# A change to a kernel

A Trainium2 kernel in raw Bass. Each change is traced through the code before it is run; then its result is given, and at the end why.

## The inputs

From the reference program:

~~~python
kernel_name = 'mk_seq_postln_d1_jaxref_r8_99d7b2'
~~~

The reference program's inputs, by name, type and shape:

~~~text
L0_attn_x: float32 [32, 256, 128]
L0_attn_qkv_w: float32 [384, 128]
L0_attn_qkv_b: float32 [384]
L0_attn_proj_w: float32 [128, 128]
L0_attn_proj_b: float32 [128]
L0_ffn_ln1_w: float32 [128]
L0_ffn_c_attn_w: float32 [128, 384]
L0_ffn_c_proj_w: float32 [128, 128]
L0_ffn_ln2_w: float32 [128]
L0_ffn_router_w: float32 [128, 8]
L0_ffn_w1: float32 [128, 2048]
L0_ffn_w2: float32 [2048, 128]
~~~

## The kernel

This version passes the check below. Parts that the changes do not touch are left out, as marked.

~~~python
import numpy as np
import concourse.bass as bass
from concourse import mybir
from contextlib import ExitStack
C = 128
SEQ, T = 32, 256
H, HD = 16, 8
E, F = 8, 256
P = 128
QUADS, J = 4, 4
PAIR = 2 * T
PAIRS = SEQ * T // PAIR
TILES = PAIR // P
NF = E * F // P
DATA = 3 * 32
ROWS = DATA + H
MSCALE = 64.0
# ... lines 18 to 20 left out
SCALE = HD ** -0.5
class Ring:
    def __init__(self, slots, base):
        self.slots, self.base, self.used = slots, base, 0
    def next(self):
# ... lines 26 to 31 stand in the diff
    def __call__(self, per, k):
        return self.i * per + (self.off * per + k + 1)
    def raw(self, per, k):
# ... lines 35 to 83 stand in the diff
    ALU, ACT, AX = mybir.AluOpType, mybir.ActivationFunctionType, mybir.AxisListType
    x_v = x.rearrange("(n t p) c -> n p t c", t=TILES, p=P)
    out_v = out.rearrange("(n t p) c -> n p t c", t=TILES, p=P)
    ctx = ExitStack()
    with ctx:
        def sb(name, shape, dt=f32):
            return ctx.enter_context(nc.sbuf_tensor(name, shape, dt))
        def sem(name):
            return ctx.enter_context(nc.semaphore(name))
        hid = sb("hid", [P, NF, PAIR])
# ... lines 94 to 102 left out
        projs = {"A": sb("proj_as", [P, C]), "B": sb("proj_bs", [P, C])}
# ... lines 104 to 106 left out
        lnw = {"B": sb("ln1s", [P, 1]), "M": sb("ln2s", [P, 1])}
# ... lines 108 to 111 left out
        epsc = sb("epsc", [P, TILES])
        halfc = sb("halfc", [P, TILES])
        order = sb("order", [P, TILES, E])
        L = {}
        for s in "AB":
            L[s] = dict(
# ... lines 118 to 127 left out
                o=sb(f"o{s}", [P, TILES, C]),
                scratch=nc.dram_tensor(f"scratch{s}", [2, 2, P, PAIR], f16, kind="Internal").ap(),
            )
            L[s]["ot"] = L[s]["o"][:, :, :].rearrange("p t c -> p (t c)")
# ... lines 132 to 138 stand in the diff
        x12 = sb("x12", [P, TILES, C])
        zm = sb("zm", [P, TILES, C])
        xsm = sb("xsm", [P, 2, PAIR], f16)
        tmp = sb("tmp", [P, 2, 4, C])
# ... lines 143 to 147 left out
        mv = {k: sb(f"mv{k}", [P, TILES, 2]) for k in ("a", "b", "m", "o")}
        ve = {k: sb(f"ve{k}", [P, TILES]) for k in ("a", "b", "m", "o")}
        rstd = {k: sb(f"rstd{k}", [P, TILES]) for k in ("a", "b", "m", "o")}
        lg = sb("lg", [P, TILES, E])
# ... lines 152 to 161 left out
        gate = sb("gate", [P, TILES, E])
        d_ps = [ctx.enter_context(nc.psum_tensor(f"d_ps{i}", [P, 512], f32)) for i in range(2)]
        a_ps = [ctx.enter_context(nc.psum_tensor(f"a_ps{i}", [P, 1024], f32)) for i in range(2)]
        u_ps = {s: ctx.enter_context(nc.psum_tensor(f"u_ps{s}", [P, 2, T], f32)) for s in "AB"}
        loaded = sem("loaded")
        rows_set = sem("rows_set")
        wait_carried = sem("wait_carried")
        consts = sem("consts")
        zeroed = sem("zeroed")
        split_w = sem("split_w")
        d_full, d_free = sem("d_full"), sem("d_free")
        a_full, a_free = sem("a_full"), sem("a_free")
        counted = []
        def csem(name):
            counted.append(sem(name))
# ... lines 177 to 201 stand in the diff
        masked = csem("masked")
# ... lines 203 to 229 stand in the diff
            def end(self):
                for s, k in self.k.items():
# ... lines 232 to 240 stand in the diff
                if hi - lo == 1:
                    turn(lo)
# ... lines 243 to 250 stand in the diff
            for dst, src in ((wa_f, w_a), (bcol[:, :], b_cols), (wb_f, w_b),
                             (idf[:, :], ident), (ropes[:, :, :], rope), (bv[:, :], bv_row.partition_broadcast(P)),
                             (pb[:, :], pb_row.partition_broadcast(P)), (projs["A"][:, :], proj_a),
                             (masks[:, :], mask), (lnw["B"][:, :], ln1), (projs["B"][:, :], proj_b),
                             (lnw["M"][:, :], ln2), (rt_f, router), (w1_f, w1),
                             (w2s[:, :, :], w2)):
                sp.dma_start(dst, src).then_inc(loaded, 16)
# ... lines 258 to 274 stand in the diff
                    q_src, k_src = B["scratch"][0], B["scratch"][1]
                    for c, h in ((0, 0), (1, 0), (2, 1)):
                        sp.dma_start(B["qp"][32 * c:32 * c + 32, :, :],
                                     q_src[h].rearrange("(q r) n -> r q n", q=QUADS)).then_inc(Z["packed"], 16)
                    for c, h in ((0, 0), (1, 1), (2, 0)):
                        for j in range(J):
                            r = 32 * c + HD * j
                            sp.dma_start(B["kz"][r:r + HD, :, j, :],
# ... lines 283 to 289 stand in the diff
                    sp.wait_ge(out_done, t(1, 1))
                    sp.dma_start(out_v[t.index(), :, :, :], yout[:, :, :]).then_inc(out_stored, 16)
            for q in counted[0::4]:
                sp.sem_inc(q, 1)
            walk(sp, do)
            sp.wait_ge(out_stored, 1 + 16 * PAIRS)
        @block.gpsimd
        def _(pool):
            for q in counted[1::4]:
                pool.sem_inc(q, 1)
            pool.sem_inc(summed, 1)
            for s in "AB":
                pool.sem_inc(S[s]["pv_done"], 3)
            pool.memset(epsc[:, :], EPS).then_inc(consts, 1)
            pool.memset(halfc[:, :], -0.5).then_inc(consts, 1)
            for e in range(E):
                pool.memset(order[:, :, e:e + 1], float(E - e))
            pool.memset(L["A"]["v"][:, :, :, :], 0.0).then_inc(consts, 1)
            pool.memset(L["B"]["v"][:, :, :, :], 0.0).then_inc(consts, 1)
            pool.wait_ge(consts, 4)
            for s in "AB":
# ... lines 311 to 336 stand in the diff
                    rsqrt("b")
                if (s, step) == ("M", "ln"):
                    rsqrt("m")
# ... lines 340 to 351 stand in the diff
                                       base=0, channel_multiplier=-1).then_inc(masked, 1)
# ... lines 353 to 359 stand in the diff
                    tm = tmp[:, n % 2]
                    pool.tensor_tensor(part[:, :, :], tm[:, 0:2, :], tm[:, 2:4, :], ALU.add).then_inc(pool_link["M"], 1)
                    pool.wait_ge(pool_link["M"], now.link("M"))
                    pool.tensor_tensor(half[:, :], part[:, 0, :], part[:, 1, :], ALU.add).then_inc(pool_link["M"], 1)
# ... lines 364 to 377 stand in the diff
                    slot, count = now.a.next()
                    n = 8 * b + u
                    act.wait_ge(a_full, count)
                    act.wait_ge(Z["pv_done"], t(16, n))
                    if s == "B" and u % 2:
# ... lines 383 to 396 stand in the diff
                    act.wait_ge(gate_done, t(1, 0))
                    act.activation(ed[:, :], diff[:, :], ACT.Exp).then_inc(ed_done, 1)
                if step == "up":
                    c, = args
# ... lines 401 to 410 stand in the diff
            for q in counted[3::4]:
                pe.sem_inc(q, 1)
            pe.wait_ge(loaded, 16 * N_LOADS)
            pe.wait_ge(rows_set, 32)
            pe.wait_ge(consts, 7)
            pe.wait_ge(split_w, 8)
            def three(dst, wide, moving):
                for n, (a, b) in enumerate(((0, 0), (1, 0), (0, 1))):
                    last = pe.matmul(dst, wide(a), moving(b), start=n == 0, stop=n == 2)
                return last
            def turned(now, src):
                slot, count = now.d.next()
                pe.wait_ge(d_free, count)
# ... lines 424 to 431 stand in the diff
                        turned(now, xin)
                    else:
                        pe.wait_ge(z_done[s], t(1, 1))
# ... lines 435 to 441 stand in the diff
                        pe.wait_ge(d_free, count)
                        three(d_ps[slot][:, :], lambda a: w[:, a, g, :], lambda b: xs[:, b, :]).then_inc(d_full, 1)
                    slot, count = now.d.next()
                    pe.wait_ge(d_free, count)
# ... lines 446 to 449 left out
                if step == "max":
                    b, q = args
                    B = L[s]
                    if b == 0 and q == 0:
                        pe.wait_ge(S[s]["packed"], t(PACKS, PACKS))
                    for qt in range(2):
# ... lines 456 to 464 left out
                        for h in range(2):
                            slot, count = now.d.next()
                            pe.wait_ge(d_free, count)
                            last = pe.matmul(d_ps[slot][:, :], wide, B["kz"][0:DATA, q, 2 * h:2 * h + 2, b * T:(b + 1) * T],
                                             start=True, stop=s == "A")
                            if s == "B":
                                last = pe.matmul(d_ps[slot][:, :].rearrange("p (j n) -> p j n", j=2)[:, :, P:T], big[:, :],
                                                 masks[:, :].unsqueeze(1).to_broadcast([P, 2, P]), start=False, stop=True)
# ... lines 473 to 479 stand in the diff
                        last = pe.transpose(d_ps[slot][0:H, qt * P:(qt + 1) * P], L[s]["mx"][:, b, qt, :], idf[:, :])
                    last.then_inc(d_full, 1)
                if step == "exp":
                    b, u = args
                    B = L[s]
# ... lines 485 to 491 left out
                    for j in range(J):
                        last = pe.matmul(a_ps[slot][:, j * n:(j + 1) * n], B["kz"][0:ROWS, q, j, b * T + kt * P:b * T + (kt + 1) * P],
                                         B["qp"][0:ROWS, q, b * T + first:(b + 1) * T], start=True, stop=True)
                    last.then_inc(a_full, 1)
                if step == "pv":
                    b, u = args
# ... lines 498 to 505 stand in the diff
                    for j in range(J):
                        last = pe.matmul(u_ps[s][32 * j:32 * j + 32, q % 2, first:T], B["v"][:, 2 * b + kt, J * q + j, :],
                                         B["pt"][:, u % 4, j, first:T], start=kt == 0, stop=kt == 1)
                    last.then_inc(Z["pv_done"], 1)
                if step == "ut":
                    b, qt = args
                    pe.wait_ge(S[s]["u_done"], t(4, 2 * b + 2))
                    slot, count = now.d.next()
                    pe.wait_ge(d_free, count)
                    for q in range(QUADS):
# ... lines 516 to 525 stand in the diff
                        last = pe.matmul(d_ps[slot][:, i * P:(i + 1) * P], L[s]["ot"][:, i * P:(i + 1) * P], projs[s][:, :],
# ... lines 527 to 533 stand in the diff
                        last = three(d_ps[slot][:, i * E:(i + 1) * E], lambda a: xsm[:, a, i * P:(i + 1) * P], lambda b: rts[:, b, :])
                    last.then_inc(d_full, 1)
                if step == "up":
                    c, = args
                    slot, count = now.a.next()
                    pe.wait_ge(a_free, count)
                    for k in range(2):
                        f = 2 * c + k
                        last = three(a_ps[slot][:, k * PAIR:(k + 1) * PAIR], lambda a: w1s[:, a, f * P:(f + 1) * P], lambda b: xsm[:, b, :])
                    last.then_inc(a_full, 1)
# ... lines 544 to 550 stand in the diff
                        for k in range(2):
                            f = 2 * (4 * g + e) + k
                            last = pe.matmul(d_ps[slot][:, e * C:(e + 1) * C], hid[:, f, tile * P:(tile + 1) * P], w2s[:, f, :],
                                             start=k == 0, stop=k == 1)
                    last.then_inc(d_full, 1)
            walk(pe, do)
        @block.vector
        def _(dve):
# ... lines 559 to 563 left out
            for f, hl in ((wa_f, lambda h: wa[:, h, :, :]), (wb_f, lambda h: wb[:, h, :, :]),
# ... lines 565 to 568 left out
                dve.tensor_tensor(hl(1), f, hl(0), ALU.subtract).then_inc(split_w, 1)
                k += 1
            dve.wait_ge(consts, 7)
            def ring(now):
# ... lines 573 to 586 stand in the diff
                    last.then_inc(stats_done[k], 1)
                def normalised(k, dst, src, done):
                    dve.wait_ge(rstd_done[k], t(1, 1))
                    for i in range(TILES):
                        last = dve.tensor_scalar(dst[:, i, :], src[:, i, :], mv[k][:, i, 0:1], rstd[k][:, i:i + 1], ALU.subtract, ALU.mult)
                    last.then_inc(done, 1)
# ... lines 593 to 631 stand in the diff
                    v = L[s]["v"]
                    for i in range(TILES):
                        src = ps[:, i * P:(i + 1) * P].rearrange("p (h d) -> p h d", d=HD)
                        if s == "A":
# ... lines 636 to 644 stand in the diff
                    for qt in range(2):
                        if s == "B" and qt == 0:
                            ps = ring(now)
                            dve.tensor_reduce(mx[:, b, 0, J * q:J * q + J], ps[:, :].rearrange("p (j n) -> p j n", j=J), AX.X, ALU.max).then_inc(d_free, 1)
                            continue
                        for h in range(2):
# ... lines 651 to 744 stand in the diff
                    tile, g = args
                    n = 2 * tile + g
# ... lines 747 to 755 stand in the diff
                    normalised("o", yout, acc, out_done)
            walk(dve, do, DVE_LINKS)
_INS = ["x", "w_a", "b_cols", "bv_row", "proj_a", "pb_row", "ln1", "w_b", "proj_b", "ln2", "router", "w1", "w2",
# ... lines 759 to 798 left out
    args = [nc.dram_tensor(f"in_{k}", arrays[k].shape, mybir.dt.from_np(arrays[k].dtype), kind="ExternalInput").ap() for k in _INS]
# ... lines 800 to 803 left out
~~~

## The check

Each version is built for the chip and then run in the instruction-level simulator with its race detector on. The run must end, and the outputs must be finite and agree with the reference within bounds. A version can fail by a data race, a semaphore race, a deadlock, NaN or inf, wrong values, a read of memory that it has not written, or a refusal by the build. The simulator fills memory that was never written with NaN and refuses most reads of bytes that still belong to an earlier tile. The race detector takes semaphore waits and drains, with what follows from them, as order. Queue order serves between TensorE's matmuls and transposes, except in the row-tile case below; on another engine it does not order a compute instruction's write after an earlier compute instruction's read, whatever the distance. It also counts as data races, when nothing orders them, two engines on one PSUM bank and 32-partition quadrant, reads included; two matmuls from different row tiles of one tiling mode into one bank and quadrant; and two Pool instructions in which different Q7 cores both read or both write the same 16 partitions, the cores being counted from each operand's start partition. A wait on an engine's compute instruction covers its earlier compute instructions. Most reads of SBUF or PSUM bytes last written under another tensor's name are refused, padding included.

## Change 1, to the kernel above

~~~diff
--- before.py
+++ after.py
@@ -26,6 +26,8 @@
         i = self.used
         self.used += 1
         return i % self.slots, self.base + (i + 1)
+    def freed(self, i):
+        return self.base + (i + 3)
 class Turn:
     def __init__(self, i, off):
         self.i, self.off = i, off
@@ -35,49 +37,63 @@
         return self.i * per + (self.off * per + k)
     def index(self):
         return self.i + self.off if self.off else self.i
-def stage_steps():
-    def attention(s):
-        steps = []
-        def maxima(b):
-            return [(s, "max", b, q) for q in range(QUADS)] + [(s, "mt", b)]
-        def weights(b):
-            out = []
-            for u in range(8):
-                out.append((s, "exp", b, u))
-                if u >= 2:
-                    out.append((s, "pv", b, u - 2))
-                if u == 6:
-                    out.append((s, "uev", b, 0))
-            return out + [(s, "pv", b, 6), (s, "pv", b, 7), (s, "uev", b, 1), (s, "ut", b, 0), (s, "ut", b, 1)]
-        steps += maxima(0)
-        steps += merge([weights(0), maxima(1)])
-        steps += weights(1)
-        return steps + [(s, "ot"), (s, "proj")]
-    a = [("A", "in"), ("A", "qkv"), ("A", "pack")] + attention("A") + [("A", "ln")]
-    b = [("B", "ln"), ("B", "in"), ("B", "qkv"), ("B", "pack")] + attention("B")
-    m = [("M", "ln"), ("M", "in"), ("M", "logits"), ("M", "route1"), ("M", "e2"), ("M", "route2")]
-    m += [("M", "up", c) for c in range(NF // 2)]
-    m += [("M", "down", t, g) for t in range(TILES) for g in range(2)]
-    m += [("M", "out")]
-    return {"A": a, "B": b, "M": m}
-def merge(lists):
+def merge(*lists):
     keyed = []
     for n, steps in enumerate(lists):
         keyed += [((k + 0.5) / len(steps), n, k, s) for k, s in enumerate(steps)]
     return [x[3] for x in sorted(keyed, key=lambda x: x[:3])]
-D_UNITS = {"A": 46, "B": 36, "M": 10}
-PACKS = 16 * (3 + 3 * J)
-A_UNITS = {"A": 16, "B": 16, "M": 8}
+def turn_steps():
+    def maxima(s, b):
+        return [(s, "max", b, q) for q in range(QUADS)] + [(s, "mt", b)]
+    def weights(s, b):
+        out = []
+        for u in range(8):
+            out.append((s, "exp", b, u))
+            if u >= 2:
+                out.append((s, "pv", b, u - 2))
+            if u == 6:
+                out.append((s, "uev", b, 0))
+        return out + [(s, "pv", b, 6), (s, "pv", b, 7), (s, "uev", b, 1), (s, "ut", b, 0), (s, "ut", b, 1)]
+    down = [("M", "down", t, g) for t in range(TILES) for g in range(2)]
+    route = [("M", k) for k in ("ln", "in", "logits", "route1", "e2", "route2")]
+    up = [("M", "up", c) for c in range(NF // 2)]
+    before_b = [("B", k) for k in ("ln", "in", "qkv", "pack")]
+    return (
+        merge(route + up, maxima("A", 0) + maxima("A", 1), before_b)
+        + merge(weights("A", 0) + weights("A", 1), maxima("B", 0) + merge(weights("B", 0), maxima("B", 1)), down[:5])
+        + merge([("A", "ot"), ("A", "proj"), ("A", "ln"), ("A0", "in"), ("A0", "qkv"), ("A0", "pack")],
+                weights("B", 1), down[5:] + [("M", "out")])
+        + [("B", "ot"), ("B", "proj")]
+    )
+SECTIONS = [
+    (0, 1, {"A0": 0}),
+    (1, 2, {"A0": 0, "A": -1}),
+    (2, 3, {"A0": 0, "A": -1, "B": -2}),
+    (3, PAIRS, {"A0": 0, "A": -1, "B": -2, "M": -3}),
+    (PAIRS, PAIRS + 1, {"A": -1, "B": -2, "M": -3}),
+    (PAIRS + 1, PAIRS + 2, {"B": -2, "M": -3}),
+    (PAIRS + 2, PAIRS + 3, {"M": -3}),
+]
+def d_units(s, step, *args):
+    if step == "max":
+        return 4 if s == "A" else 3
+    if step == "qkv":
+        return 5 if s == "A0" else 3
+    return int(step in ("in", "mt", "ut", "ot", "proj", "logits", "down"))
+def a_units(s, step, *args):
+    return int(step in ("exp", "up"))
 def sections():
-    stages = stage_steps()
     out = []
     for lo, hi, offs in SECTIONS:
-        lists = [stages[s] for s in "MBA" if s in offs]
-        out.append((lo, hi, offs, interleave(lists)))
+        steps = [x for x in turn_steps() if x[0] in offs]
+        d_at, a_at, nd, na = {}, {}, 0, 0
+        for x in steps:
+            d_at[x], a_at[x] = nd, na
+            nd, na = nd + d_units(*x), na + a_units(*x)
+        assert nd % 2 == 0 and na % 2 == 0
+        out.append((lo, hi, offs, steps, d_at, a_at, nd, na))
     return out
-SECTIONS = [(0, PAIRS, {"A": 0, "B": 0, "M": 0})]
-def interleave(lists):
-    return [x for l in lists[::-1] for x in l]
+PACKS = 16 * (3 + 3 * J)
 def program(nc, x, w_a, b_cols, bv_row, proj_a, pb_row, ln1, w_b, proj_b, ln2, router, w1, w2,
             ident, rope, mask, ones_rows, out):
     f32, f16 = mybir.dt.float32, mybir.dt.float16
@@ -132,7 +148,8 @@
         xin = sb("xin", [P, TILES, C])
         xpb = sb("xpb", [P, TILES, C])
         rot = sb("rot", [P, 4, PAIR])
-        ya = sb("ya", [P, TILES, C])
+        ya = xpb
+        x1r = sb("x1r", [P, TILES, C])
         x1 = sb("x1", [P, TILES, C])
         zb = sb("zb", [P, TILES, C])
         x2 = sb("x2", [P, TILES, C])
@@ -177,25 +194,17 @@
             return counted[-1]
         x_loaded = csem("x_loaded")
         xpb_done = csem("xpb_done")
-        rot_done = csem("rot_done")
+        split_done = csem("split_done")
         out_stored = csem("out_stored")
         out_done = csem("out_done")
-        x1_done, x2_done = csem("x1_done"), csem("x2_done")
+        x1_done = csem("x1_done")
         S = {}
         for s in "AB":
             S[s] = {k: csem(f"{k}_{s}") for k in (
-                "xs_done",
-                "split_done",
                 "stored",
                 "packed",
-                "v_done",
-                "mx_done",
-                "mt_done",
-                "exp_done",
                 "pv_done",
                 "u_done",
-                "o_done",
-                "ot_done",
             )}
             S[s]["mrows"] = [csem(f"mrows{b}_{s}") for b in range(2)]
         x12_done = csem("x12_done")
@@ -203,27 +212,29 @@
         z_done = {s: csem(f"z_done{s}") for s in "BM"}
         stats_done = {k: csem(f"stats_done_{k}") for k in ("a", "b", "m", "o")}
         rstd_done = {k: csem(f"rstd_done_{k}") for k in ("a", "b", "m", "o")}
-        xsm_done = csem("xsm_done")
         diff_done, ed_done, gate_done = csem("diff_done"), csem("ed_done"), csem("gate_done")
-        hid_done = csem("hid_done")
-        gated = csem("gated")
         summed = csem("summed")
-        dve_link = {s: sem(f"dve_link_{s}") for s in "ABM"}
-        pool_link = {s: sem(f"pool_link_{s}") for s in "ABM"}
-        DVE_LINKS = {"A": 7, "B": 9, "M": 19}
-        POOL_LINKS = {"A": 5, "B": 1, "M": 18}
+        dve_link = {s: sem(f"dve_link_{s}") for s in ("A0", "A", "B", "M")}
+        pool_link = {s: sem(f"pool_link_{s}") for s in ("A0", "A", "B", "M")}
+        DVE_LINKS = {"A0": 1, "A": 5, "B": 9, "M": 18}
+        POOL_LINKS = {"A0": 4, "A": 1, "B": 1, "M": 18}
         N_LOADS = 15
         plan = sections()
         class Now:
-            def __init__(self, i, lo, offs, base, links=None):
+            def __init__(self, i, section, base, links):
+                lo, _, offs, _, self.d_at, self.a_at, nd, na = section
                 self.turn = {s: Turn(i, o) for s, o in offs.items()}
-                nd = sum(D_UNITS[s] for s in offs)
-                na = sum(A_UNITS[s] for s in offs)
-                if isinstance(i, int):
-                    self.d, self.a = Ring(2, base[0]), Ring(2, base[1])
-                else:
-                    self.d, self.a = Ring(2, i * nd + (base[0] - lo * nd)), Ring(2, i * na + (base[1] - lo * na))
+                self.d = Ring(2, (i - lo) * nd + base[0] if isinstance(i, int) else i * nd + (base[0] - lo * nd))
+                self.a = Ring(2, (i - lo) * na + base[1] if isinstance(i, int) else i * na + (base[1] - lo * na))
                 self.per, self.k = links, {s: 0 for s in offs}
+            def d_done(self, *step, unit=0):
+                return self.d.freed(self.d_at[step] + unit)
+            def a_done(self, *step):
+                return self.a.freed(self.a_at[step])
+            def d_before(self):
+                return self.d.base + 2
+            def a_before(self):
+                return self.a.base + 2
             def link(self, s):
                 self.k[s] += 1
                 return self.turn[s].raw(self.per[s], self.k[s])
@@ -232,9 +243,10 @@
                     assert self.per is None or k == self.per[s], (s, k, self.per[s])
         def walk(eng, do, links=None):
             base = [0, 0]
-            for lo, hi, offs, steps in plan:
+            for section in plan:
+                lo, hi, _, steps, _, _, nd, na = section
                 def turn(i):
-                    now = Now(i, lo, offs, tuple(base), links)
+                    now = Now(i, section, tuple(base), links)
                     for step in steps:
                         do(now, *step)
                     now.end()
@@ -243,8 +255,8 @@
                 else:
                     with eng.Fori(lo, hi) as i:
                         turn(i)
-                base[0] += (hi - lo) * sum(D_UNITS[s] for s in offs)
-                base[1] += (hi - lo) * sum(A_UNITS[s] for s in offs)
+                base[0] += (hi - lo) * nd
+                base[1] += (hi - lo) * na
         block = ctx.enter_context(nc.Block())
         @block.sync
         def _(sp):
@@ -258,17 +270,21 @@
             sp.wait_ge(zeroed, 2)
             for s in "AB":
                 sp.dma_start(L[s]["kz"][DATA:ROWS, :, :, :], ones_rows).then_inc(rows_set, 16)
-            def do(now, s, step, *args):
-                t = now.turn[s]
-                if (s, step) == ("A", "in"):
-                    sp.wait_ge(S["A"]["xs_done"], t(1, 0))
+            def do(now, stage, step, *args):
+                t = now.turn[stage]
+                s = "A" if stage == "A0" else stage
+                if stage == "A0" and step == "in":
+                    sp.wait_ge(d_free, now.d_before())
                     sp.wait_ge(xpb_done, t(1, 0))
                     sp.dma_start(xin[:, :, :], x_v[t.index(), :, :, :]).then_inc(x_loaded, 16)
                 if step == "pack":
                     B, Z = L[s], S[s]
                     sp.wait_ge(Z["packed"], t(PACKS, 0))
                     for w in range(2):
-                        sp.wait_ge(Z["split_done"], t(2, w + 1))
+                        if s == "A":
+                            sp.wait_ge(split_done, t(2, w + 1))
+                        else:
+                            sp.wait_ge(d_free, now.d_done("B", "qkv", unit=w))
                         sp.dma_start(B["scratch"][w].rearrange("h p n -> p h n"), B["qs"][:, w, :, :]).then_inc(Z["stored"], 16)
                     sp.wait_ge(Z["pv_done"], t(16, 3))
                     sp.wait_ge(Z["stored"], t(32, 32))
@@ -283,7 +299,7 @@
                                          k_src[h].rearrange("(q j d) n -> j d q n", q=QUADS, j=J)[j]).then_inc(Z["packed"], 16)
                 if step == "mt":
                     b, = args
-                    sp.wait_ge(S[s]["mt_done"], t(2, b + 1))
+                    sp.wait_ge(d_free, now.d_done(s, "mt", b))
                     for q in range(QUADS):
                         sp.dma_start(L[s]["qp"][DATA:ROWS, q, b * T:(b + 1) * T], L[s]["mt"][:, b, :]).then_inc(S[s]["mrows"][b], 16)
                 if step == "out":
@@ -311,26 +327,27 @@
                 pool.memset(L[s]["v"][:, :, :, HD:HD + 1], 1.0).then_inc(consts, 1)
             pool.wait_ge(loaded, 16 * N_LOADS)
             pool.tensor_scalar(big[:, :], idf[:, :], DIAG, 0.0, ALU.mult, ALU.add).then_inc(consts, 1)
-            def do(now, s, step, *args):
-                t = now.turn[s]
+            def do(now, stage, step, *args):
+                t = now.turn[stage]
+                s = "A" if stage == "A0" else stage
                 def rsqrt(k, per_pair_credit=True):
                     pool.wait_ge(stats_done[k], t(1, 1))
-                    pool.tensor_tensor(ve[k][:, :], mv[k][:, :, 1], epsc[:, :], ALU.add).then_inc(pool_link[s], 1)
-                    pool.wait_ge(pool_link[s], now.link(s))
+                    pool.tensor_tensor(ve[k][:, :], mv[k][:, :, 1], epsc[:, :], ALU.add).then_inc(pool_link[stage], 1)
+                    pool.wait_ge(pool_link[stage], now.link(stage))
                     pool.tensor_tensor(rstd[k][:, :], ve[k][:, :], halfc[:, :], ALU.pow).then_inc(rstd_done[k], 1)
-                if (s, step) == ("A", "in"):
+                if stage == "A0" and step == "in":
                     pool.wait_ge(x_loaded, t(16, 16))
                     pool.wait_ge(x1_done, t(1, 0))
                     pool.tensor_tensor(xpb[:, :, :], xin[:, :, :], pb[:, :].unsqueeze(1).to_broadcast([P, TILES, C]), ALU.add).then_inc(xpb_done, 1)
-                if (s, step) == ("A", "qkv"):
+                if stage == "A0" and step == "qkv":
                     for w in range(2):
-                        pool.wait_ge(rot_done, t(4, 2 * w + 2))
+                        pool.wait_ge(d_free, now.d_done("A0", "qkv", unit=2 * w + 1))
                         pool.wait_ge(S["A"]["stored"], t(32, 0))
-                        pool.tensor_tensor(L["A"]["qs"][:, w, 0, :], rot[:, 2 * w, :], rot[:, 2 * w + 1, :], ALU.add).then_inc(pool_link["A"], 1)
-                        pool.wait_ge(pool_link["A"], now.link("A"))
-                        pool.tensor_tensor(rot[:, 2 * w, :], rot[:, 2 * w, :], rot[:, 2 * w + 1, :], ALU.add).then_inc(pool_link["A"], 1)
-                        pool.wait_ge(pool_link["A"], now.link("A"))
-                        pool.tensor_tensor(L["A"]["qs"][:, w, 1, :], rot[:, 2 * w, :], L["A"]["qs"][:, w, 0, :], ALU.subtract).then_inc(S["A"]["split_done"], 1)
+                        pool.tensor_tensor(L["A"]["qs"][:, w, 0, :], rot[:, 2 * w, :], rot[:, 2 * w + 1, :], ALU.add).then_inc(pool_link["A0"], 1)
+                        pool.wait_ge(pool_link["A0"], now.link("A0"))
+                        pool.tensor_tensor(rot[:, 2 * w, :], rot[:, 2 * w, :], rot[:, 2 * w + 1, :], ALU.add).then_inc(pool_link["A0"], 1)
+                        pool.wait_ge(pool_link["A0"], now.link("A0"))
+                        pool.tensor_tensor(L["A"]["qs"][:, w, 1, :], rot[:, 2 * w, :], L["A"]["qs"][:, w, 0, :], ALU.subtract).then_inc(split_done, 1)
                 if (s, step) == ("A", "ln"):
                     rsqrt("a")
                 if (s, step) == ("B", "ln"):
@@ -340,12 +357,12 @@
                 if (s, step) == ("M", "out"):
                     rsqrt("o")
                 if (s, step) == ("B", "proj"):
-                    pool.wait_ge(x2_done, t(1, 1))
-                    pool.tensor_tensor(x12[:, :, :], x2[:, :, :], x1[:, :, :], ALU.add).then_inc(x12_done, 1)
+                    pool.wait_ge(d_free, now.d_done("B", "proj"))
+                    pool.tensor_tensor(x12[:, :, :], x2[:, :, :], x1r[:, :, :], ALU.add).then_inc(x12_done, 1)
                 if (s, step) == ("B", "exp"):
                     b, u = args
                     kt = u % 2
-                    pool.wait_ge(S["B"]["exp_done"], t(16, 8 * b + u + 1))
+                    pool.wait_ge(a_free, now.a_done("B", "exp", b, u))
                     pool.sem_inc(wait_carried, 1)
                     v = L["B"]["pt"][:, u % 4, :, kt * P:(kt + 1) * P]
                     pool.affine_select(out=v, in_=v, pattern=[[0, J], [1, P]], compare_op=ALU.is_ge, fill=0.0,
@@ -353,7 +370,7 @@
                 if (s, step) == ("M", "down"):
                     tile, g = args
                     n = 2 * tile + g
-                    pool.wait_ge(gated, t(8, n + 1))
+                    pool.wait_ge(d_free, now.d_done("M", "down", tile, g))
                     if n == 0:
                         pool.wait_ge(out_done, t(1, 0))
                         pool.wait_ge(x12_done, t(1, 1))
@@ -364,14 +381,15 @@
                     pool.wait_ge(pool_link["M"], now.link("M"))
                     pool.tensor_tensor(acc[:, tile, :], half[:, :], x12[:, tile, :] if g == 0 else acc[:, tile, :], ALU.add).then_inc(summed, 1)
                     pool.wait_ge(summed, t(8, n + 2))
-            walk(pool, do, {"A": POOL_LINKS["A"], "B": POOL_LINKS["B"], "M": POOL_LINKS["M"]})
+            walk(pool, do, POOL_LINKS)
         @block.scalar
         def _(act):
             for q in counted[2::4]:
                 act.sem_inc(q, 1)
             act.sem_inc(a_free, 2)
-            def do(now, s, step, *args):
-                t = now.turn[s]
+            def do(now, stage, step, *args):
+                t = now.turn[stage]
+                s = "A" if stage == "A0" else stage
                 if step == "exp":
                     b, u = args
                     B, Z = L[s], S[s]
@@ -383,14 +401,12 @@
                         dst, src = B["pt"][:, u % 4, :, P:T], a_ps[slot][:, 0:J * P].rearrange("p (j n) -> p j n", j=J)
                     else:
                         dst, src = B["pt"][:, u % 4, :, :], a_ps[slot][:, :].rearrange("p (j n) -> p j n", j=J)
-                    act.activation(dst, src, ACT.Exp, scale=SCALE).then_inc(Z["exp_done"], 1)
-                    act.wait_ge(Z["exp_done"], t(16, n + 1))
-                    act.sem_inc(a_free, 1)
+                    act.activation(dst, src, ACT.Exp, scale=SCALE).then_inc(a_free, 1)
                 if step == "uev":
                     b, half_ = args
                     B, Z = L[s], S[s]
                     act.wait_ge(Z["pv_done"], t(16, 8 * b + 4 * half_ + 4 + 3))
-                    act.wait_ge(Z["o_done"], t(4, 2 * b))
+                    act.wait_ge(d_free, now.d_done(s, "ut", 0, 1) if b else now.d_before())
                     act.activation(B["u"][:, 2 * half_:2 * half_ + 2, :], u_ps[s][:, :, :], ACT.Copy).then_inc(Z["u_done"], 1)
                 if step == "e2":
                     act.wait_ge(diff_done, t(1, 1))
@@ -401,10 +417,8 @@
                     slot, count = now.a.next()
                     act.wait_ge(a_full, count)
                     if c == 0:
-                        act.wait_ge(gated, t(8, 0))
-                    act.activation(hid[:, 2 * c:2 * c + 2, :], a_ps[slot][:, :].rearrange("p (c n) -> p c n", c=2), ACT.Gelu).then_inc(hid_done, 1)
-                    act.wait_ge(hid_done, t(8, c + 1))
-                    act.sem_inc(a_free, 1)
+                        act.wait_ge(d_free, now.d_before())
+                    act.activation(hid[:, 2 * c:2 * c + 2, :], a_ps[slot][:, :].rearrange("p (c n) -> p c n", c=2), ACT.Gelu).then_inc(a_free, 1)
             walk(act, do)
         @block.tensor
         def _(pe):
@@ -424,8 +438,9 @@
                 for i in range(TILES):
                     last = pe.transpose(d_ps[slot][:, i * P:(i + 1) * P], src[:, i, :], idf[:, :])
                 last.then_inc(d_full, 1)
-            def do(now, s, step, *args):
-                t = now.turn[s]
+            def do(now, stage, step, *args):
+                t = now.turn[stage]
+                s = "A" if stage == "A0" else stage
                 if step == "in":
                     if s == "A":
                         pe.wait_ge(x_loaded, t(16, 16))
@@ -435,7 +450,7 @@
                         turned(now, zb if s == "B" else zm)
                 if step == "qkv":
                     xs, w = L[s]["xs"], wa if s == "A" else wb
-                    pe.wait_ge(S[s]["xs_done"], t(1, 1))
+                    pe.wait_ge(d_free, now.d_done(stage, "in"))
                     n_t = 4 if s == "A" else 2
                     for g in range(n_t):
                         slot, count = now.d.next()
@@ -473,7 +488,7 @@
                             last.then_inc(d_full, 1)
                 if step == "mt":
                     b, = args
-                    pe.wait_ge(S[s]["mx_done"], t(2, b + 1))
+                    pe.wait_ge(d_free, now.d_done(s, "max", b, QUADS - 1, unit=3 if s == "A" else 2))
                     slot, count = now.d.next()
                     pe.wait_ge(d_free, count)
                     for qt in range(2):
@@ -498,8 +513,11 @@
                     B, Z = L[s], S[s]
                     q, kt = u // 2, u % 2
                     if b == 0 and u == 0:
-                        pe.wait_ge(Z["v_done"], t(1, 1))
-                    pe.wait_ge(masked if s == "B" else Z["exp_done"], t(16, 8 * b + u + 1))
+                        pe.wait_ge(d_free, now.d_before() if s == "A" else now.d_done("B", "qkv", unit=2))
+                    if s == "A":
+                        pe.wait_ge(a_free, now.a_done("A", "exp", b, u))
+                    else:
+                        pe.wait_ge(masked, t(16, 8 * b + u + 1))
                     if u % 4 == 0:
                         pe.wait_ge(Z["u_done"], t(4, 2 * b + u // 4))
                     first = P if s == "B" and kt else 0
@@ -516,10 +534,10 @@
                         last = pe.transpose(d_ps[slot][:, q * P:(q + 1) * P], L[s]["u"][:, q, qt * P:(qt + 1) * P], idf[:, :])
                     last.then_inc(d_full, 1)
                 if step == "ot":
-                    pe.wait_ge(S[s]["o_done"], t(4, 4))
+                    pe.wait_ge(d_free, now.d_done(s, "ut", 1, 1))
                     turned(now, L[s]["o"])
                 if step == "proj":
-                    pe.wait_ge(S[s]["ot_done"], t(1, 1))
+                    pe.wait_ge(d_free, now.d_done(s, "ot"))
                     slot, count = now.d.next()
                     pe.wait_ge(d_free, count)
                     for i in range(TILES):
@@ -527,7 +545,7 @@
                                          start=True, stop=True)
                     last.then_inc(d_full, 1)
                 if step == "logits":
-                    pe.wait_ge(xsm_done, t(1, 1))
+                    pe.wait_ge(d_free, now.d_done("M", "in"))
                     slot, count = now.d.next()
                     pe.wait_ge(d_free, count)
                     for i in range(TILES):
@@ -544,7 +562,7 @@
                 if step == "down":
                     tile, g = args
                     if g == 0:
-                        pe.wait_ge(hid_done, t(8, 8))
+                        pe.wait_ge(a_free, now.a_done("M", "up", NF // 2 - 1))
                     slot, count = now.d.next()
                     pe.wait_ge(d_free, count)
                     for e in range(4):
@@ -573,14 +591,15 @@
                 slot, count = now.d.next()
                 dve.wait_ge(d_full, count)
                 return d_ps[slot]
-            def do(now, s, step, *args):
-                t = now.turn[s]
-                link = dve_link[s]
+            def do(now, stage, step, *args):
+                t = now.turn[stage]
+                s = "A" if stage == "A0" else stage
+                link = dve_link[stage]
                 def stats_of(k, src):
                     for i in range(TILES):
                         last = dve.bn_stats(stats[k][:, i, :], src[:, i, :])
                     last.then_inc(link, 1)
-                    dve.wait_ge(link, now.link(s))
+                    dve.wait_ge(link, now.link(stage))
                     dve.sem_inc(wait_carried, 1)
                     for i in range(TILES):
                         last = dve.bn_aggr(mv[k][:, i, :], stats[k][:, i, :])
@@ -593,39 +612,31 @@
                 if step == "in":
                     xs = xsm if s == "M" else L[s]["xs"]
                     if s == "M":
-                        dve.wait_ge(hid_done, t(8, 0))
+                        dve.wait_ge(a_free, now.a_before())
                     ps = ring(now)
                     if s == "A":
                         dve.tensor_copy(xs[:, 0, :], ps[:, :]).then_inc(link, 1)
-                        dve.wait_ge(link, now.link(s))
-                        dve.tensor_tensor(xs[:, 1, :], ps[:, :], xs[:, 0, :], ALU.subtract).then_inc(S["A"]["xs_done"], 1)
-                        dve.wait_ge(S["A"]["xs_done"], t(1, 1))
+                        dve.wait_ge(link, now.link(stage))
+                        dve.tensor_tensor(xs[:, 1, :], ps[:, :], xs[:, 0, :], ALU.subtract).then_inc(d_free, 1)
                     else:
                         dve.tensor_scalar(xs[:, 0, :], ps[:, :], lnw[s][:, 0:1], None, ALU.mult).then_inc(link, 1)
-                        dve.wait_ge(link, now.link(s))
-                        done = xsm_done if s == "M" else S[s]["xs_done"]
-                        dve.scalar_tensor_tensor(xs[:, 1, :], ps[:, :], lnw[s][:, 0:1], xs[:, 0, :], ALU.mult, ALU.subtract).then_inc(done, 1)
-                        dve.wait_ge(done, t(1, 1))
-                    dve.sem_inc(d_free, 1)
-                if (s, step) == ("A", "qkv"):
-                    dve.wait_ge(S["A"]["split_done"], t(2, 0))
+                        dve.wait_ge(link, now.link(stage))
+                        dve.scalar_tensor_tensor(xs[:, 1, :], ps[:, :], lnw[s][:, 0:1], xs[:, 0, :], ALU.mult, ALU.subtract).then_inc(d_free, 1)
+                if stage == "A0" and step == "qkv":
+                    dve.wait_ge(split_done, t(2, 0))
                     for g in range(4):
                         ps = ring(now)
                         dve.scalar_tensor_tensor(rot[:, g, :].rearrange("p (b n) -> p b n", b=2), ps[:, :].rearrange("p (b n) -> p b n", b=2),
                                                  bcol[:, g:g + 1], ropes[:, g % 2, :].unsqueeze(1).to_broadcast([P, 2, T]),
-                                                 ALU.add, ALU.mult).then_inc(rot_done, 1)
-                        dve.wait_ge(rot_done, t(4, g + 1))
-                        dve.sem_inc(d_free, 1)
+                                                 ALU.add, ALU.mult).then_inc(d_free, 1)
                 if (s, step) == ("B", "qkv"):
                     dve.wait_ge(S["B"]["stored"], t(32, 0))
                     for g in range(2):
                         ps = ring(now)
                         qs = L["B"]["qs"]
                         dve.tensor_copy(qs[:, g, 0, :], ps[:, :]).then_inc(link, 1)
-                        dve.wait_ge(link, now.link(s))
-                        dve.tensor_tensor(qs[:, g, 1, :], ps[:, :], qs[:, g, 0, :], ALU.subtract).then_inc(S["B"]["split_done"], 1)
-                        dve.wait_ge(S["B"]["split_done"], t(2, g + 1))
-                        dve.sem_inc(d_free, 1)
+                        dve.wait_ge(link, now.link(stage))
+                        dve.tensor_tensor(qs[:, g, 1, :], ps[:, :], qs[:, g, 0, :], ALU.subtract).then_inc(d_free, 1)
                 if step == "qkv":
                     dve.wait_ge(S[s]["pv_done"], t(16, 3))
                     ps = ring(now)
@@ -636,9 +647,7 @@
                             last = dve.tensor_tensor(v[:, i, :, 0:HD], src, bv[:, :].rearrange("p (h d) -> p h d", d=HD), ALU.add)
                         else:
                             last = dve.tensor_copy(v[:, i, :, 0:HD], src)
-                    last.then_inc(S[s]["v_done"], 1)
-                    dve.wait_ge(S[s]["v_done"], t(1, 1))
-                    dve.sem_inc(d_free, 1)
+                    last.then_inc(d_free, 1)
                 if step == "max":
                     b, q = args
                     mx = L[s]["mx"]
@@ -651,94 +660,84 @@
                             ps = ring(now)
                             at = J * q + 2 * h
                             dve.tensor_reduce(mx[:, b, qt, at:at + 2], ps[:, :].rearrange("p (j n) -> p j n", j=2), AX.X, ALU.max).then_inc(d_free, 1)
-                    if q == QUADS - 1:
-                        dve.wait_ge(d_free, now.d.base + (now.d.used + 2))
-                        dve.sem_inc(S[s]["mx_done"], 1)
                 if step == "mt":
                     b, = args
                     for bb in range(2):
                         dve.wait_ge(S[s]["mrows"][bb], t(64, 0))
                     ps = ring(now)
-                    dve.tensor_scalar(L[s]["mt"][:, b, :], ps[0:H, 0:T], -1.0 / MSCALE, None, ALU.mult).then_inc(S[s]["mt_done"], 1)
-                    dve.wait_ge(S[s]["mt_done"], t(2, b + 1))
-                    dve.sem_inc(d_free, 1)
+                    dve.tensor_scalar(L[s]["mt"][:, b, :], ps[0:H, 0:T], -1.0 / MSCALE, None, ALU.mult).then_inc(d_free, 1)
                 if step == "ut":
                     b, qt = args
                     B = L[s]
                     ps = ring(now)
                     v = ps[:, :].rearrange("p (h r) -> p h r", r=32)
                     dve.reciprocal(B["rec"][:, qt, :], v[:, :, HD]).then_inc(link, 1)
-                    dve.wait_ge(link, now.link(s))
+                    dve.wait_ge(link, now.link(stage))
                     dve.tensor_tensor(B["o"][:, 2 * b + qt, :].rearrange("p (h d) -> p h d", d=HD), v[:, :, 0:HD],
-                                      B["rec"][:, qt, :].unsqueeze(2).to_broadcast([P, H, HD]), ALU.mult).then_inc(S[s]["o_done"], 1)
-                    dve.wait_ge(S[s]["o_done"], t(4, 2 * b + qt + 1))
-                    dve.sem_inc(d_free, 1)
+                                      B["rec"][:, qt, :].unsqueeze(2).to_broadcast([P, H, HD]), ALU.mult).then_inc(d_free, 1)
                 if step == "ot":
                     ps = ring(now)
-                    dve.tensor_copy(L[s]["ot"], ps[:, :]).then_inc(S[s]["ot_done"], 1)
-                    dve.wait_ge(S[s]["ot_done"], t(1, 1))
-                    dve.sem_inc(d_free, 1)
+                    dve.tensor_copy(L[s]["ot"], ps[:, :]).then_inc(d_free, 1)
                 if step == "proj":
                     if s == "A":
                         dve.wait_ge(xpb_done, t(1, 1))
                         dst, res = ya, xpb
                     else:
                         dve.wait_ge(x12_done, t(1, 0))
-                        dst, res = x2, x1
+                        dst, res = x2, x1r
                     ps = ring(now)
-                    dve.tensor_tensor(dst[:, :, :], ps[:, :].rearrange("p (t c) -> p t c", t=TILES), res[:, :, :], ALU.add).then_inc(link, 1)
-                    dve.wait_ge(link, now.link(s))
-                    dve.sem_inc(d_free, 1)
-                    if s == "B":
-                        dve.sem_inc(x2_done, 1)
+                    dve.tensor_tensor(dst[:, :, :], ps[:, :].rearrange("p (t c) -> p t c", t=TILES), res[:, :, :], ALU.add).then_inc(d_free, 1)
                 if (s, step) == ("A", "ln"):
+                    dve.wait_ge(d_free, now.d_done("A", "proj"))
                     stats_of("a", ya)
+                    normalised("a", x1, ya, x1_done)
+                if (s, step) == ("B", "ln"):
+                    dve.wait_ge(x1_done, t(1, 1))
+                    stats_of("b", x1)
                     dve.wait_ge(x12_done, t(1, 0))
-                    normalised("a", x1, ya, x1_done)
-                    dve.wait_ge(x1_done, t(1, 1))
-                if (s, step) == ("B", "ln"):
-                    stats_of("b", x1)
+                    dve.tensor_copy(x1r[:, :, :], x1[:, :, :]).then_inc(link, 1)
+                    dve.wait_ge(link, now.link(stage))
                     normalised("b", zb, x1, z_done["B"])
                 if (s, step) == ("M", "ln"):
+                    dve.wait_ge(d_free, now.d_before())
                     stats_of("m", x2)
                     dve.wait_ge(out_stored, t(16, 0))
                     normalised("m", zm, x2, z_done["M"])
                 if step == "logits":
                     ps = ring(now)
-                    dve.tensor_copy(lg[:, :, :], ps[:, 0:TILES * E].rearrange("p (t e) -> p t e", e=E)).then_inc(link, 1)
-                    dve.wait_ge(link, now.link(s))
-                    dve.sem_inc(d_free, 1)
+                    dve.tensor_copy(lg[:, :, :], ps[:, 0:TILES * E].rearrange("p (t e) -> p t e", e=E)).then_inc(d_free, 1)
                 def wide(ap):
                     return ap.unsqueeze(2).to_broadcast([P, TILES, E])
                 def choose(n, src):
                     dve.tensor_reduce(best[:, n, :], src, AX.X, ALU.max).then_inc(link, 1)
-                    dve.wait_ge(link, now.link(s))
+                    dve.wait_ge(link, now.link(stage))
                     dve.tensor_tensor(eq[:, :, :], src, wide(best[:, n, :]), ALU.is_ge).then_inc(link, 1)
-                    dve.wait_ge(link, now.link(s))
+                    dve.wait_ge(link, now.link(stage))
                     dve.tensor_tensor(eq[:, :, :], eq[:, :, :], order[:, :, :], ALU.mult).then_inc(link, 1)
-                    dve.wait_ge(link, now.link(s))
+                    dve.wait_ge(link, now.link(stage))
                     dve.tensor_reduce(turn_[:, :], eq[:, :, :], AX.X, ALU.max).then_inc(link, 1)
-                    dve.wait_ge(link, now.link(s))
+                    dve.wait_ge(link, now.link(stage))
                     dve.tensor_tensor(sel[:, n, :, :], eq[:, :, :], wide(turn_[:, :]), ALU.is_equal).then_inc(link, 1)
-                    dve.wait_ge(link, now.link(s))
+                    dve.wait_ge(link, now.link(stage))
                 if step == "route1":
+                    dve.wait_ge(d_free, now.d_done("M", "logits"))
                     choose(0, lg[:, :, :])
                     dve.scalar_tensor_tensor(rest[:, :, :], sel[:, 0, :, :], -3.0e38, lg[:, :, :], ALU.mult, ALU.add).then_inc(link, 1)
-                    dve.wait_ge(link, now.link(s))
+                    dve.wait_ge(link, now.link(stage))
                     choose(1, rest[:, :, :])
                     dve.tensor_tensor(diff[:, :], best[:, 1, :], best[:, 0, :], ALU.subtract).then_inc(diff_done, 1)
                 if step == "route2":
                     dve.wait_ge(ed_done, t(1, 1))
                     dve.tensor_scalar(den[:, :], ed[:, :], 1.0, None, ALU.add).then_inc(link, 1)
-                    dve.wait_ge(link, now.link(s))
+                    dve.wait_ge(link, now.link(stage))
                     dve.reciprocal(wts[:, 0, :], den[:, :]).then_inc(link, 1)
-                    dve.wait_ge(link, now.link(s))
+                    dve.wait_ge(link, now.link(stage))
                     dve.tensor_tensor(wts[:, 1, :], wts[:, 0, :], ed[:, :], ALU.mult).then_inc(link, 1)
-                    dve.wait_ge(link, now.link(s))
+                    dve.wait_ge(link, now.link(stage))
                     for n in range(2):
                         last = dve.tensor_tensor(gsel[:, n, :, :], sel[:, n, :, :], wide(wts[:, n, :]), ALU.mult)
                     last.then_inc(link, 1)
-                    dve.wait_ge(link, now.link(s))
+                    dve.wait_ge(link, now.link(stage))
                     dve.tensor_tensor(gate[:, :, :], gsel[:, 0, :, :], gsel[:, 1, :, :], ALU.add).then_inc(gate_done, 1)
                     dve.wait_ge(gate_done, t(1, 1))
                 if step == "down":
@@ -747,9 +746,7 @@
                     dve.wait_ge(summed, t(8, n))
                     ps = ring(now)
                     dve.tensor_tensor(tmp[:, n % 2], ps[:, :].rearrange("p (e c) -> p e c", e=4),
-                                      gate[:, tile, 4 * g:4 * g + 4].unsqueeze(2).to_broadcast([P, 4, C]), ALU.mult).then_inc(gated, 1)
-                    dve.wait_ge(gated, t(8, n + 1))
-                    dve.sem_inc(d_free, 1)
+                                      gate[:, tile, 4 * g:4 * g + 4].unsqueeze(2).to_broadcast([P, 4, C]), ALU.mult).then_inc(d_free, 1)
                 if (s, step) == ("M", "out"):
                     dve.wait_ge(summed, t(8, 8 + 1))
                     stats_of("o", acc)
~~~

### Trace

1. Diff, hunk by hunk.
 - `Ring.freed(i)` is new: base + i + 3.
 - `stage_steps`/`interleave` become `turn_steps`, built with `merge(*lists)`. `SECTIONS` becomes a pipeline with offsets A0 0, A -1, B -2, M -3. `d_units`/`a_units` and the index maps `d_at`, `a_at` are new.
 - `ya` becomes `xpb`; `x1r` is new.
 - Semaphores `xs_done`, `mx_done`, `exp_done`, `o_done`, `gated`, `hid_done` and others go; `split_done` is now one semaphore, for A only. Link semaphores and counts change.
 - `Now` gains `d_done`, `a_done`, `d_before`, `a_before`; `walk` unpacks the new plan.
 - SP, Pool, ACT, PE and DVE: waits move to `d_free`/`a_free`, and increments move onto the consuming instruction.
 - DVE `ln` of B copies `x1` into `x1r`.

2. Sizes. PAIR = 512, TILES = 4, PAIRS = 16, NF = 16. `ya` frees 4*128*4 = 2048 bytes and `x1r` takes 2048, so SBUF space does not grow.

3. Ring arithmetic. Unit i waits for a free count of base+i+1, with 2 initial credits (`act.sem_inc(a_free, 2)`). After unit i is freed the count is base+i+3, which matches `freed`. `d_before` = base+2 means that all earlier units are freed. The d units are A0 6, A 40, B 36, M 10. The sections give 6, 46, 82, 92, 86, 46, 10, all even, so slots stay aligned. The a units are 0, 16, 32, 40, 40, 24, 8, also even.

4. Link counts. DVE A0: `in` 1. DVE A: four `ut` and one stats = 5. DVE B: stats, copy, `in`, two in `qkv`, four `ut` = 9. DVE M: 1 + 1 + 11 + 4 + 1 = 18. Pool A0: 4; A: 1; B: 1; M: 2 + 8*2 = 18. All match, so the assertion in `end` holds.

5. Does `ya = xpb` lose data? `proj` of A adds in place over identical elements. Pool rewrites `xpb` in A0 `in` after `x1_done, t(1, 0)`. With A0 at i this asks for i+1, so `x1` of pair i-1 is written and its read of `xpb` is over. The ("A","ln") step precedes ("A0","in") in one list. Closed.

6. Is `x1` overwritten while B reads it? ("B","ln") of the turn stands in the first part, ("A","ln") in the third. DVE's write of `x1` follows `rstd_done["a"]`, which follows `stats_done["a"]`, a later DVE instruction than B's reads. That wait covers them. `x1r` is written after `x12_done, t(1, 0)`, so Pool's previous read is over. Closed.

7. `rot`: DVE waits `split_done, t(2, 0)`; Pool waits unit 2w+1 of A0 `qkv`, by which both `rot` slices of w are complete. A's `v` is written in the third part after `pv_done, t(16, 3)` = 16i+4, that is all pv of pairs before i given 4 initial credits. PE's first pv of the next turn waits `d_before`. Closed.

8. Does the new interleaving keep cross-engine waits pointing backwards? One wait points forwards in the step list. PE at pv u = 4 executes `pe.wait_ge(Z["u_done"], t(4, 2 * b + u // 4))`. For b = 0 and pair index 0 this is 0 + 1 + 1 = 2. `u_done` begins at 1 from the `counted` credit, so `uev(b,0)` must have run. In `weights` the order is exp 6, pv 4, `uev` 0: the `uev` stands after the pv that waits for it. This works only if ACT can reach `uev` without needing PE work placed after pv 4.

9. Positions inside `weights` (20 entries): exp0 0, exp1 1, exp2 2, pv0 3, exp3 4, pv1 5, exp4 6, pv2 7, exp5 8, pv3 9, exp6 10, pv4 11, uev0 12, exp7 13, pv5 14, pv6 15, pv7 16, uev1 17, ut 18, 19.

10. Second part: `merge(weights("A", 0) + weights("A", 1), maxima("B", 0) + merge(weights("B", 0), maxima("B", 1)), down[:5])`. The lengths are 40, 5+25 = 30 and 5.
 - A's pv4/uev0 of b=0: keys 11.5/40 = .2875 and 12.5/40 = .3125. B's keys nearby are 8.5/30 = .2833 and 9.5/30 = .3167, so no B step lies between. A down step (.3) does, and ACT does nothing in it.
 - A's pv4/uev0 of b=1: .7875 and .8125. B's nearby keys are .7833 and .8167, so none lies between.

11. B's pv4/uev0 of b=0. In the inner merge, the maxima keys are .1, .3, .5, .7, .9. pv4 has 11.5/20 = .575, so three maxima come first: inner index 14, list index 19, key 19.5/30 = .65. uev0 has 12.5/20 = .625, also after three: inner index 15, list index 20, key 20.5/30 = .6833. A's index 26 has key 26.5/40 = .6625, which lies between. Index 26 is entry 6 of `weights("A", 1)`: ("A","exp",1,4).

12. The resulting order is ("B","pv",0,4), ("A","exp",1,4), ("B","uev",0,0). Filtering by section keeps it wherever A and B are both present, first at i = 2 (A pair 1, B pair 0).
 - PE: at B pv 4 it waits for `u_done_B` >= 2. Only ACT's `uev` activation increments it beyond the credit. PE's matmuls for A exp(1,4), with their `a_full` increment, come afterwards.
 - ACT: after B exp(0,6) it takes A exp(1,4): `slot, count = now.a.next()` and `act.wait_ge(a_full, count)`. That count needs the PE unit that is stuck behind pv 4. B's `uev` is behind this wait.
 Each waits for the other, whatever the timing.

13. Could something let either pass? The extra credit of 3 goes only to `pv_done`. `u_done` is not credited beyond 1 in the printed lines, and the ut wait `t(4, 2 * b + 2)` agrees with that. `a_full` counts one per PE unit and A exp(1,4) has its own. PE is an in-order stream; the Trainium skill allows only weight loads to be pulled ahead, with matmuls in program order, and a semaphore wait in the sequence blocks what follows. ACT's queue is strict FIFO. The cycle does not open.

14. Does it happen before another fault? At i = 0 only A0 runs. At i = 1, A0 and A run, where pv4 and uev0 have no foreign ACT step between them. B's `mt` wait uses unit 2 of its last max, `uev` with b=1 waits for ("ut",0,1), and `pack` of B waits units 0 and 1 of its `qkv`; all these keys exist and point backwards. No earlier race shows in these turns.

15. Weighing: buffers, ring counts and link counts hold. The merge places an A exp between B's pv 4 and the evacuation it needs, and from the third turn PE and ACT wait on each other on every schedule. The forecast is a deadlock.

Verdict before the run: it deadlocks (chance of passing: 4 in 100).

### Result

The version deadlocked.

~~~text
DeadlockException: Deadlock detected!
simulate(): machine quiescent with 43 timeline(s) still parked — deadlock:
  core 0 I-1292: parked on SemWait { wait: SyncWait { sync_type: semaphore, id: 108, ant_name: Some("a_full"), wait_mode: sem_ge_imm, wait_value: Some(36), wait_reg: None }, receive_overhead_ns: 4 }
  core 0 I-177: parked on SemWait { wait: SyncWait { sync_type: semaphore, id: 107, ant_name: Some("d_free"), wait_mode: sem_ge_imm, wait_value: Some(120), wait_reg: None }, receive_overhead_ns: 0 }
  core 0 I-2614: parked on SemWait { wait: SyncWait { sync_type: semaphore, id: 125, ant_name: Some("u_done_B"), wait_mode: sem_ge_imm, wait_value: Some(2), wait_reg: None }, receive_overhead_ns: 29 }
  core 0 I-512: parked on SemWait { wait: SyncWait { sync_type: semaphore, id: 109, ant_name: Some("a_free"), wait_mode: sem_ge_imm, wait_value: Some(40), wait_reg: None }, receive_overhead_ns: 8 }
[cut]
~~~

## Trying a fix

Step 12 found this: PE waits for `u_done_B` at 2 in B `pv` 4, ACT for `a_full` at 36 in A `exp` (1,4), ahead of B's `uev`. The printed message is cut. A repair must put `uev` 0 before `pv` 4 in `weights`, whatever the merge.

~~~diff
--- before.py
+++ after.py
@@ -50,8 +50,8 @@
         for u in range(8):
             out.append((s, "exp", b, u))
+            if u == 6:
+                out.append((s, "uev", b, 0))
             if u >= 2:
                 out.append((s, "pv", b, u - 2))
-            if u == 6:
-                out.append((s, "uev", b, 0))
         return out + [(s, "pv", b, 6), (s, "pv", b, 7), (s, "uev", b, 1), (s, "ut", b, 0), (s, "ut", b, 1)]
     down = [("M", "down", t, g) for t in range(TILES) for g in range(2)]
~~~

`uev` 0 needs only `pv` 0 to 3, all listed before it, and `pv` 4 then waits backwards. A merge keeps each list's order, so no foreign step can close the cycle again. Unit and link counts stay. The risk is a race in turns never reached before, or an alias in left-out lines; the printed waits for `x1r`, `xpb`, `x12` and `hid` appear to hold, so a pass is likely. Chance of passing: 85 in 100.

The patched version passed the check.

The pass confirms that the reordered list runs to its end without deadlock or race; nothing ran on a chip. The patch cures the fault and adds no wait. "A repair must put `uev` 0 before `pv` 4" is too strict: a merge that lets no ACT step of another stage fall between the two would also break this cycle. "needs only `pv` 0 to 3" is too narrow: `uev` also waits on `d_free`, for `ut` (0,1) when b is 1, which stands earlier too. No second place needs it: `uev` 1 already precedes the next half's `pv` 0.

## Why change 1 failed

On in-order engines that share one step list, a wait supplied by an earlier step of the same stage stays safe in every merge that keeps the order of each stage's steps. A wait supplied by a later step works only while the producer's engine meets nothing before that step that needs work the waiting engine does after the wait. The rule comes from the code's waits and in-order queues. Before the change the stages stood one after another, so no foreign ACT step fell between `pv` 4 and `uev`. A chip would hang too: the Trainium skill's PSUM page calls ScalarE's queue strict FIFO, and its page on debugging hangs names unsatisfiable semaphore waits as a cause.

The trace in hindsight. The forecast was right, by the true cause. Steps 8 to 12 decided it and hold: the forward-pointing `u_done` wait, then the merge keys that place A exp(1,4) in the gap. The printed waits settle the doubt of step 13, whether PE or ACT could slip past. The deadlock message says nothing on the buffer reuse of steps 5 to 7. The patched version differs from the failing one in this order alone and passed, so no fault in that reuse showed in its run.

To carry over. When step lists of several stages are merged into one order for in-order engines, look for a wait whose producer stands later in the list, and work out the merge keys to see whether a step falls into the gap that makes the producer's engine wait for later work of the waiting engine.
